# A change to a kernel

A Trainium2 kernel in raw Bass. Each change is traced through the code before it is run; then its result is given, and at the end why.

## The inputs

From the reference program:

~~~python
kernel_name = 'mk_seq_postln_d4_jaxref_r8_66d21c'
~~~

The reference program's inputs, by name, type and shape:

~~~text
L0_attn_tokens: float32 [8, 256, 128]
L0_attn_norm_w: float32 [128]
L0_attn_a: float32 [16, 64, 64]
L0_attn_b: float32 [16, 8, 64]
L0_attn_c: float32 [16, 64, 8]
L0_attn_skip: float32 [16, 8]
L0_attn_w_out: float32 [128, 128]
L0_attn_b_out: float32 [128]
L0_ffn_router_w: float32 [8, 128]
L0_ffn_w1: float32 [8, 128, 256]
L0_ffn_w2: float32 [8, 256, 128]
L1_attn_latent_queries: float32 [1, 64, 16, 8]
L1_attn_W_k: float32 [128, 128]
L1_attn_W_v: float32 [128, 128]
L1_attn_W_g: float32 [1024, 128]
L1_attn_W_p: float32 [128, 128]
L1_ffn_gate_w: float32 [64, 128]
L1_ffn_gate_bias: float32 [64]
L1_ffn_eg_w: float32 [64, 64, 128]
L1_ffn_eu_w: float32 [64, 64, 128]
L1_ffn_ed_w: float32 [64, 128, 64]
L1_ffn_sg_w: float32 [128, 128]
L1_ffn_su_w: float32 [128, 128]
L1_ffn_sd_w: float32 [128, 128]
L2_attn_Wq: float32 [128, 128]
L2_attn_Wk: float32 [128, 128]
L2_attn_Wv: float32 [128, 256]
L2_attn_Wg: float32 [128, 256]
L2_attn_Wgk: float32 [128, 4]
L2_attn_bgk: float32 [4]
L2_attn_Wo: float32 [256, 128]
L2_attn_gnorm_w: float32 [64]
L2_ffn_router_w: float32 [160, 128]
L2_ffn_expert_bias: float32 [160]
L2_ffn_w_gate: float32 [160, 64, 128]
L2_ffn_w_down: float32 [160, 128, 64]
L2_ffn_w_gate_shared: float32 [64, 128]
L2_ffn_w_down_shared: float32 [128, 64]
L3_attn_ln1_w: float32 [6, 128]
L3_attn_ln1_b: float32 [6, 128]
L3_attn_wq: float32 [6, 128, 128]
L3_attn_wk: float32 [6, 128, 128]
L3_attn_wv: float32 [6, 128, 128]
L3_attn_wo: float32 [6, 128, 128]
L3_attn_bo: float32 [6, 128]
L3_attn_ln2_w: float32 [6, 128]
L3_attn_ln2_b: float32 [6, 128]
L3_attn_w1: float32 [6, 128, 512]
L3_attn_w2: float32 [6, 512, 128]
L3_ffn_router_prob: float32 [4, 256, 4]
L3_ffn_norm_w: float32 [128]
L3_ffn_norm_b: float32 [128]
L3_ffn_q_w: float32 [128, 128]
L3_ffn_q_b: float32 [128]
L3_ffn_k_w: float32 [128, 128]
L3_ffn_k_b: float32 [128]
L3_ffn_v_w: float32 [128, 128]
L3_ffn_v_b: float32 [128]
L3_ffn_o_w: float32 [128, 128]
L3_ffn_o_b: float32 [128]
~~~

## The kernel

This version passes the check below. Parts that the changes do not touch are left out, as marked.

~~~python
from contextlib import ExitStack
import numpy as np
import concourse.bass as bass
from concourse import mybir
STAGES = '01234567'
F32 = mybir.dt.float32
BF16 = mybir.dt.bfloat16
F16 = mybir.dt.float16
ALU = mybir.AluOpType
ACT = mybir.ActivationFunctionType
AX = mybir.AxisListType
B, T, C = 8, 256, 128
# ... lines 13 to 44 left out
def layernorm_phase(nc, S, src, dst, eps=LN_EPS, gain=None, shift=None, out=None, sync=None, pool=None, ready=None):
# ... lines 46 to 51 left out
    with (nc.sbuf_tensor(f"ln_stat{S.sems.n}", [P, NT, 6], F32) as stats,
# ... lines 53 to 61 left out
        def _(pe):
# ... lines 63 to 67 left out
            if out is None:
# ... lines 69 to 74 left out
        def _(dve):
# ... lines 76 to 93 left out
            def normalise(g):
                for i in range(4 * g, 4 * g + 4):
                    last = nc.vector.tensor_scalar(rows[:, i, :], ps[:, g, i % 4 * C:(i % 4 + 1) * C], mv[:, i, 0:1],
                                                   rstd[:, i:i + 1], ALU.subtract, ALU.mult)
# ... lines 98 to 106 left out
            if out is None:
                for g in range(G + 1):
# ... lines 109 to 112 left out
                    if g > 0:
                        cut = slice((g - 1) * QW, g * QW)
                        dve.wait_ge(high_s, g)
                        nc.vector.tensor_tensor(S.x_lo[:, cut], dst[:, cut], S.x_hi[:, cut], ALU.subtract)
        @block.scalar
        def _(act):
# ... lines 119 to 128 left out
            if ready is not None:
                act.wait_ge(*ready)
            if out is None:
                for g in range(G):
                    act.wait_ge(back, g + 1)
                    q = dst[:, g * QW:(g + 1) * QW]
                    if gain is None:
# ... lines 136 to 139 left out
        def _(engine):
            if pool is not None:
                pool(engine)
        @block.sync
        def _(sp):
            if sync is not None:
                sync(sp)
            if out is not None:
# ... lines 148 to 152 left out
def l0_attn(nc, S, A):
# ... lines 154 to 158 left out
    with ExitStack() as ctx:
# ... lines 160 to 243 left out
        def _(pool):
# ... lines 245 to 247 left out
            nc.gpsimd.tensor_tensor(b_s[32:64], b_w[32:64], b_s[32:64], ALU.subtract).then_inc(b_s_done, 1)
# ... lines 249 to 252 left out
            nc.gpsimd.tensor_tensor(c_lo, c_w[:], c_hi, ALU.subtract).then_inc(c_done, 1)
# ... lines 254 to 368 left out
        def _(dve):
# ... lines 370 to 384 left out
            def xn_low(g):
                dve.wait_ge(xn_s, g + 1)
                nc.vector.tensor_tensor(by_parity(xn_lo, g), by_time(xnT, g), by_parity(xn_hi, g), ALU.subtract)\
# ... lines 388 to 392 left out
            nc.vector.tensor_tensor(at_lo, a_t[:], at_hi, ALU.subtract).then_inc(atlo_s, 1)
# ... lines 394 to 400 left out
            for t in range(T):
                for g in range(2):
                    dve.wait_ge(full_done[g], t + 1)
                    cut = slice(g * W, (g + 1) * W)
                    nc.vector.tensor_tensor(s_lo[:, t % (2 * K), cut], s_full[:, g, t % 2, :],
                                            s_hi[:, t % (2 * K), cut], ALU.subtract).then_inc(lo_done[g], 1)
# ... lines 407 to 416 left out
class Router:
    def __init__(self, nc, S, ctx, tag, E, EX, rows, w_router, top_k, score, weigh, bias=None, groups=None):
        def sb(name, shape, dt=F32):
            return ctx.enter_context(nc.sbuf_tensor(f"{tag}_{name}", shape, dt))
        self.nc, self.S, self.E, self.EX, self.rows, self.w_router, self.top_k = nc, S, E, EX, rows, w_router, top_k
# ... lines 422 to 441 left out
    def sync(self, sp):
        sp.dma_start(self.wr[:], self.w_router).then_inc(self.got, 16)
        if self.bias is not None:
            sp.dma_start(self.bias_sb[:], self.bias).then_inc(self.got, 16)
    def tensor(self, pe, seed):
        nc, ps, E = self.nc, self.S.psum, self.E
        pe.wait_ge(self.got, 16 if self.bias is None else 32)
# ... lines 449 to 496 left out
    def vector(self, dve):
# ... lines 498 to 516 left out
        def scores(h):
            half = self.halves[h]
            wide = self.bias_sb[:].unsqueeze(1).broadcast_to([P, NT // 2, E])
            if self.bias is not None:
# ... lines 521 to 543 left out
        def weights(h):
# ... lines 545 to 548 left out
            if self.weigh == "softmax":
                choose(h, sc, E, top_k, TAKEN, self.replaced)
                nc.vector.tensor_tensor(chosen, self.replaced[:, half, 0:E], values, ALU.not_equal)
                nc.vector.tensor_tensor(raw[:, half, :], values, self.top[:, half, 0:1].broadcast_to([P, NT // 2, E]),
                                        ALU.subtract).then_inc(self.biased, 1)
# ... lines 554 to 557 left out
            else:
                choose(h, sc, E, top_k, 0.0, self.replaced)
                nc.vector.tensor_tensor(chosen, values, self.replaced[:, half, 0:E], ALU.subtract)
# ... lines 561 to 575 left out
def experts_phase(nc, S, ctx, tag, weights, halves, func, gated, UB, route):
# ... lines 577 to 620 left out
    with nc.Block(no_gpsimd_drain=True) as block:
# ... lines 622 to 641 left out
        def _(pool):
            if halves:
                nc.gpsimd.memset(comb[:, 0, :], 1.0).then_inc(comb_got[0], 16)
            def low(at, k):
                pool.wait_ge(hi_done, at(k // NQ, NQ, k % NQ + 1))
                nc.gpsimd.tensor_tensor(hw_lo[:, k % HB, :], weighted(k), hw_hi[:, k % HB, :], ALU.subtract)\
                    .then_inc(lo_pool, 1)
            def body(at, turn, first):
                for s in range(UB):
# ... lines 651 to 656 left out
                    nc.gpsimd.tensor_tensor(w_lo[:, s, :], stage[:, s, :], w_hi[:, s, :], ALU.subtract)\
# ... lines 658 to 665 left out
        def _(pe):
            route.tensor(pe, open_sums)
            def product(out, cols, s, n):
                cut = slice(n * QW, (n + 1) * QW)
                for a, b in ((w_hi, x_hi), (w_hi, x_lo), (w_lo, x_hi)):
                    last = nc.tensor.matmul(out, a[:, s, cols], b[:, cut], start=(a is w_hi and b is x_hi),
                                            stop=(a is w_lo))
# ... lines 673 to 725 left out
        def _(dve):
            route.vector(dve)
            def low(at, k):
                dve.wait_ge(hi_done, at(k // NQ, NQ, k % NQ + 1))
                nc.vector.tensor_tensor(hw_lo[:, k % HB, :], weighted(k), hw_hi[:, k % HB, :], ALU.subtract)\
# ... lines 731 to 774 left out
def wait(eng, sem, j, k, unroll=2):
    if not isinstance(j, int):
        eng.wait_ge(sem, j * unroll + k)
    elif k > 0:
        eng.wait_ge(sem, k)
def split_on(dve, sem, count, hi, lo, full):
    nc = dve.bass
    nc.vector.tensor_copy(hi, full).then_inc(sem, 1)
    dve.wait_ge(sem, count)
    return nc.vector.tensor_tensor(lo, full, hi, ALU.subtract)
# ... lines 785 to 789 left out
def l1_attn(nc, S, A):
# ... lines 791 to 797 left out
    with (nc.sbuf_tensor("la_w", [P, WN], F32) as w,
# ... lines 799 to 817 left out
        with (nc.sbuf_tensor("la_kc", [P, 2, 512], F32) as kc,
# ... lines 819 to 852 left out
            def _(dve):
# ... lines 854 to 877 left out
                for b in range(B):
                    dve.wait_ge(v_high, b + 1)
                    for n in range(NCH):
                        r = slice(n * L, (n + 1) * L)
                        last = nc.vector.tensor_tensor(v_lo[r, b, :, n, 0:2 * D],
                                                       ps[r, 4 + b % 4, 0:P].rearrange("p (c d) -> p c d", c=NP),
                                                       v_hi[r, b, :, n, 0:2 * D], ALU.subtract)
# ... lines 885 to 887 left out
        with (nc.sbuf_tensor("lb_mx", [P, 2, NP * NCH], F32) as mx,
# ... lines 889 to 942 left out
            def _(dve):
                def step(j, k):
                    if live(j, k, B):
# ... lines 946 to 951 left out
                        nc.vector.tensor_tensor(z[:, q, :].rearrange("p (c n) -> p c n", n=L), s4,
                                                mx[:, q, :].unsqueeze(2).broadcast_to([P, NP * NCH, L]), ALU.subtract)\
                            .then_inc(sub_s, 1)
                    if live(j, k - 1, B):
                        q = (k - 1) % 2
                        wait(dve, t_hi, j, k)
                        nc.vector.tensor_tensor(pt_lo[:, q, :], turned, pt_hi[:, q, :], ALU.subtract).then_inc(t_lo, 1)
                    if live(j, k - 2, B):
# ... lines 960 to 977 left out
                        nc.vector.tensor_tensor(lo, o[:, :, 1, :], hi, ALU.subtract).then_inc(at_s, 1)
# ... lines 979 to 984 left out
        with (nc.sbuf_tensor("lc_mx", [P, 2, H], F32) as mx,
# ... lines 986 to 1040 left out
            def _(dve):
                def step(j, k):
                    if live(j, k, NT):
# ... lines 1044 to 1049 left out
                        nc.vector.tensor_tensor(z[:, q, :].rearrange("p (c n) -> p c n", n=L), g3,
                                                mx[:, q, :].unsqueeze(2).broadcast_to([P, H, L]), ALU.subtract)\
                            .then_inc(sub_s, 1)
                    if live(j, k - 1, NT):
                        q = (k - 1) % 2
                        wait(dve, t_hi, j, k)
                        nc.vector.tensor_tensor(et_lo[:, q, :], turned, et_hi[:, q, :], ALU.subtract).then_inc(t_lo, 1)
# ... lines 1057 to 1085 left out
def l2_attn(nc, S, A):
    H, DK, DV = 4, 32, 64
    HV = H * DV
    TB = T // P
# ... lines 1090 to 1092 left out
    with ExitStack() as ctx:
# ... lines 1094 to 1117 left out
        with (nc.sbuf_tensor("lg_w", [P, WN], F32) as w,
# ... lines 1119 to 1185 left out
            def _(dve):
# ... lines 1187 to 1191 left out
                for n in range(NQ):
                    cut = slice(n * QW, (n + 1) * QW)
                    dve.wait_ge(qk_hi, n + 1)
                    for h in range(H):
                        r = slice(h * DK, (h + 1) * DK)
                        nc.vector.tensor_tensor(q_lo[r, h, cut], ps[r, n, :], q_hi[r, h, cut], ALU.subtract)
                    nc.vector.tensor_tensor(k_lo[:, cut], ps[:, 4 + n, :], k_hi[:, cut], ALU.subtract).then_inc(qk_lo, 1)
                for i in range(NT):
# ... lines 1200 to 1202 left out
                    nc.vector.tensor_tensor(v_lo[:, i, :], ps[:, a, 0:HV], v_hi[:, i, :], ALU.subtract).then_inc(v_done, 1)
# ... lines 1204 to 1210 left out
                nc.vector.tensor_tensor(z[:], z[:], lg[:], ALU.subtract).then_inc(log_s, 1)
# ... lines 1212 to 1222 left out
        with (nc.sbuf_tensor("lh_dec", [P, 2, PAIRS], F32) as dec,
# ... lines 1224 to 1282 left out
            def _(dve):
                def step(j, k):
                    if live(j, k, B * H):
# ... lines 1286 to 1288 left out
                        for a, (lo, hi) in enumerate(((0, T), (T, PAIRS))):
                            mine = G[:, a, bass.ds(seq, 1), h:h + 1].rearrange("p b h -> p (b h)")
                            last = nc.vector.tensor_scalar(dec[:, k % 2, lo:hi], ps[:, k % 2, lo:hi], mine, 0.0,
                                                           ALU.subtract, ALU.min)
# ... lines 1293 to 1300 left out
                    if live(j, k - 2, B * H):
                        wait(dve, hi_s, j, k - 1, U)
                        nc.vector.tensor_tensor(at_lo[:, (k - 2) % 4, :], at[:, k % 2, :], at_hi[:, (k - 2) % 4, :],
                                                ALU.subtract).then_inc(lo_s, 1)
# ... lines 1305 to 1315 left out
        with (nc.sbuf_tensor("li_sd", [P, NT, H], F32) as sd,
# ... lines 1317 to 1327 left out
            def _(dve):
# ... lines 1329 to 1336 left out
                for n in range(NQ):
                    dve.wait_ge(t_hi, n + 1)
                    nc.vector.tensor_tensor(on_lo[:, n], ps[:, 2 * (n % 2):2 * (n % 2) + 2, :], on_hi[:, n],
                                            ALU.subtract).then_inc(t_lo, 1)
# ... lines 1341 to 1362 left out
def l3_attn(nc, S, A):
    DEPTH = A["lj_w"].shape[0]
    H, DH, FF = 8, 16, 4
# ... lines 1366 to 1371 left out
    with ExitStack() as ctx:
# ... lines 1373 to 1381 left out
        q, qm, qs, qr = sb("lj_q", [P, NT * H, DH]), sb("lj_qm", [P, NT * H]), sb("lj_qs", [P, NT * H]), sb("lj_qr", [P, NT * H])
# ... lines 1383 to 1441 left out
        def _(pool):
            def split(layer, n):
# ... lines 1444 to 1450 left out
                nc.gpsimd.tensor_tensor(w_lo[:, layer % 2, run], w[:, layer % 2, run], w_hi[:, layer % 2, run],
                                        ALU.subtract).then_inc(w_split, 1)
            for n in range(3):
                split(0, n)
            for g, layer, step in turns():
                at = norm_at(layer, step, "lo")
                if at and 0 <= at[1] - at[0] < DEPTH:
# ... lines 1458 to 1461 left out
                    nc.gpsimd.tensor_tensor(x_lo[:, cut(g)], y[:, cut(g)], x_hi[:, cut(g)], ALU.subtract)\
# ... lines 1463 to 1465 left out
                if g == 0 and step == STEP["mixlo"]:
                    pool.wait_ge(mix_high, layer + 1)
                    nc.gpsimd.tensor_tensor(mix_lo[:], mix[:], mix_hi[:], ALU.subtract).then_inc(mix_low, 1)
                if step == STEP["qmul"]:
                    run = cut(g, HG)
                    pool.wait_ge(q_rec, nth(layer, g))
                    nc.gpsimd.tensor_tensor(q[:, run, :], q[:, run, :], qr[:, run].unsqueeze(2).broadcast_to([P, HG, DH]),
# ... lines 1473 to 1577 left out
        def _(act):
            nc.scalar.preload_act_table_set("natural_log_exp_and_others")
# ... lines 1580 to 1638 left out
        def _(dve):
            dve.wait_ge(got, 32)
            for g, layer, step in turns():
# ... lines 1642 to 1658 left out
                if layer < DEPTH and step == STEP["bnm"]:
                    dve.wait_ge(in_rstd[1], nth(layer + 1, g))
                    for i in range(4 * g, 4 * g + 4):
                        last = nc.vector.tensor_scalar(rows[:, cut(i, C)], top[:, i % 4 * C:(i % 4 + 1) * C], mv[:, i, 0:1],
                                                       rstd[:, i:i + 1], ALU.subtract, ALU.mult)
# ... lines 1664 to 1670 left out
                if step == STEP["qsub"]:
                    heads, run = low.rearrange("p (g d) -> p g d", d=DH), cut(g, HG)
# ... lines 1673 to 1675 left out
                    nc.vector.tensor_tensor(q[:, run, :], heads, qm[:, run].unsqueeze(2).broadcast_to([P, HG, DH]),
                                            ALU.subtract).then_inc(q_sub, 1)
                if step == STEP["qsum"]:
                    run = cut(g, HG)
                    dve.wait_ge(q_exp, nth(layer, g))
                    nc.vector.tensor_reduce(qs[:, run], q[:, run, :], AX.X, ALU.add).then_inc(q_sum, 1)
                    dve.wait_ge(q_sum, nth(layer, g))
                    nc.vector.reciprocal(qr[:, run], qs[:, run]).then_inc(q_rec, 1)
                if step == STEP["own"]:
                    dve.wait_ge(k_exp, nth(layer, g))
                    nc.vector.reciprocal(k_rec[:, pair], k_sum[:, pair]).then_inc(k_recs, 1)
                    dve.wait_ge(c_up, nth(layer, g))
                    nc.vector.tensor_tensor(c[:, cut(g, 2 * P)].rearrange("p (b d) -> p b d", b=2),
                                            top[:, 0:2 * P].rearrange("p (b d) -> p b d", b=2),
                                            own[:].unsqueeze(1).broadcast_to([P, 2, P]), ALU.mult).then_inc(c_on, 1)
                if step == STEP["cw"]:
                    dve.wait_ge(k_recs, nth(layer, g))
                    dve.wait_ge(w_up, nth(layer, g))
                    nc.vector.tensor_tensor(cw[:, cut(g, 2 * P)].rearrange("p (b d) -> p b d", b=2),
                                            top[:, 2 * P:4 * P].rearrange("p (b d) -> p b d", b=2),
                                            k_rec[:, pair].unsqueeze(2).broadcast_to([P, 2, P]), ALU.mult).then_inc(w_on, 1)
                if step == STEP["xa"]:
                    dve.wait_ge(y_up, nth(layer, g))
                    nc.vector.scalar_tensor_tensor(out=xT[:, cut(g)], in0=low, scalar=cols[:, layer, 2:3],
                                                   in1=(xT if layer else x0)[:, cut(g)], op0=ALU.add, op1=ALU.add)\
                        .then_inc(x_att, 1)
                for k in range(FF):
                    if step == STEP[f"l{k}"]:
                        dve.wait_ge(h_high[k], nth(layer, g))
                        nc.vector.scalar_tensor_tensor(out=h_lo[:, g, k, :], in0=low, scalar=0.0, in1=h_hi[:, g, k, :],
                                                       op0=ALU.max, op1=ALU.subtract).then_inc(h_low[k], 1)
                if step == STEP["xf"]:
                    dve.wait_ge(down, nth(layer, g))
                    if layer == DEPTH - 1:
                        dve.wait_ge(x_both, nth(0, g))
                    nc.vector.scalar_tensor_tensor(out=xT[:, cut(g)], in0=top, scalar=1.0 - SLOPE,
                                                   in1=(x0 if layer == DEPTH - 1 else xT)[:, cut(g)],
                                                   op0=ALU.mult, op1=ALU.add).then_inc(x_ffn, 1)
def l3_ffn(nc, S, A):
    H, DH, E = 8, 16, 4
    HG, QT = H // 4, T // E
    TB = T // P
    W32 = 32
    SC = C ** -0.5
    ps = S.psum
    WT = (2 * HG + 1) * E + 5
    WN = WT * P
    QUADS = B * HG
    PAIRS = 2 * QUADS
    with ExitStack() as ctx:
        def sb(name, shape, dt=F32):
            return ctx.enter_context(nc.sbuf_tensor(name, shape, dt))
        w = sb("lq_w", [P, WN])
        w_hi, w_lo = sb("lq_whi", [P, WN], F16), sb("lq_wlo", [P, WN], F16)
        cols, v_b, sel = sb("lq_cols", [P, 2 + 2 * HG + E]), sb("lq_vb", [P, P]), sb("lq_sel", [P, P])
        ones = sb("lq_ones", [P, P], BF16)
        x2 = sb("lq_x2", [P, N])
        q_hi, q_lo, k_hi, k_lo = (sb(f"lq_{n}", [P, 2, HG, 2 * T], F16) for n in ("qhi", "qlo", "khi", "klo"))
        v = sb("lq_v", [P, 2, 2 * TB, H, W32])
        neg = sb("lq_neg", [P, 2, 4, TB])
        neg_parts = sb("lq_negparts", [P, 2, TB, 4, W32], BF16)
        neg_rows = sb("lq_negrows", [P, 2, T], BF16)
        e = sb("lq_e", [P, 4, 2, TB, T])
        u_sb = sb("lq_u", [P, 2, HG, T])
        logs, rec, o = sb("lq_logs", [P, HG * T]), sb("lq_rec", [P, HG * T]), sb("lq_o", [P, HG * T])
        o_hi, o_lo = sb("lq_ohi", [P, HG * T], F16), sb("lq_olo", [P, HG * T], F16)
        cols_got, w_got, rest_got, w_hi_s, w_lo_s = S.sems.new("lq_cols_got", "lq_w_got", "lq_rest_got", "lq_w_hi", "lq_w_lo")
        def load(sp):
            sp.dma_start(cols[:], A["lq_cols"]).then_inc(cols_got, 16)
            sp.dma_start(w[:], A["lq_w"]).then_inc(w_got, 16)
            sp.dma_start(v_b[:], A["lq_vb"]).then_inc(rest_got, 16)
            sp.dma_start(sel[:], A["lq_sel"]).then_inc(rest_got, 16)
            sp.wait_ge(rest_got, 32)
        def split(pool):
            nc.gpsimd.memset(v[:], 0.0)
            nc.gpsimd.memset(ones[:], 1.0)
            nc.gpsimd.memset(neg_parts[:], 0.0)
            pool.wait_ge(cols_got, 16)
            for n in range(E):
                c = 2 + 2 * HG + n
                quarter = [t[:].rearrange("p (b n t) -> p n b t", b=B, n=E)[:, n] for t in (x2, S.xT)]
                nc.gpsimd.tensor_scalar(quarter[0], quarter[1], 2.0, cols[:, c:c + 1], ALU.mult, ALU.add)
            pool.wait_ge(w_got, 16)
# ... lines 1759 to 1766 stand in the diff
        q_up, k_up, v_up, q_hi_s, k_hi_s, q_lo_s, k_lo_s, v_s, s_up, max_s, neg_hi_s, neg_s, neg_up, neg_on, t_up, exp_s = \
            S.sems.new(*(f"lq_{n}" for n in (
                "q_up", "k_up", "v_up", "q_hi", "k_hi", "q_lo", "k_lo", "v_on", "s_up", "max", "neg_hi", "neg", "neg_up",
                "neg_on", "t_up", "exp")))
        u_up, u_on, sums_up, logs_s, rec_s, o_s, o_hi_s, o_lo_s, y_up, y_on = S.sems.new(*(f"lq_{n}" for n in (
            "u_up", "u_on", "sums_up", "logs", "rec", "o", "o_hi", "o_lo", "y_up", "y_on")))
        block = ctx.enter_context(nc.Block(no_gpsimd_drain=True))
        STEPS = PAIRS + 12
        FILLS = {1: ("q", 0), 2: ("k", 0), 3: ("q", 1), 5: ("k", 1), 6: ("v", 0), 7: ("v", 1)}
        FIRST_BANK = {1: 4, 2: 5, 3: 6, 5: 7, 6: 2, 7: 3}
        def wait(eng, sem, count):
            if count > 0:
                eng.wait_ge(sem, count)
        def fills(s):
            if s == -1:
                return [(0, kind, n, FIRST_BANK[at]) for at, (kind, n) in FILLS.items()]
            m = s // 8 + 1
            if s >= 0 and s % 8 in FILLS and m < B // 2:
                return [(m, *FILLS[s % 8], 6)]
            return []
        def pair(p):
            return p if 0 <= p < PAIRS else None
        def quad(s, lag):
            n = (s - lag) // 2
            return n if (s - lag) % 2 == 0 and 0 <= n < QUADS else None
        def batch(s, lag):
            b = (s - lag) // 4
            return b if (s - lag) % 4 == 0 and 0 <= b < B else None
        def heads(p):
            b, a, r = p // 4, p % 4 // 2, p % 2 * 2
            return b, a, [slice(W32 * n, W32 * n + W32) for n in (r, r + 1)]
        def by_quarter(t):
            return t.rearrange("p (b n t) -> p n b t", b=2, n=E)
        @block.tensor
        def _(pe):
            free = {6: (None, 0), 7: (None, 0)}
            def claim(bank, sem, count):
                if bank in free:
                    before, seen = free[bank]
                    if before is not None:
                        pe.wait_ge(before, seen)
                    free[bank] = (sem, count)
            def project(m, kind, n, bank):
                x = [t[:, m * 2 * T:(m + 1) * 2 * T] for t in (S.x_hi, S.x_lo)]
                if kind == "v":
                    claim(bank, v_s, 2 * m + n + 1)
                    for i in range(TB):
                        at = (2 * HG * E + 2 * i) * P
                        last = products(nc, ps[:, bank, i * T:(i + 1) * T],
                                        [t[:, n * T + i * P:n * T + (i + 1) * P] for t in x],
                                        (w_hi[:, at:at + 2 * P], w_lo[:, at:at + 2 * P]))
                    last.then_inc(v_up, 1)
                else:
                    claim(bank, q_lo_s if kind == "q" else k_lo_s, 2 * m + n + 1)
                    for i in range(E):
                        last = products(nc, by_quarter(ps[:, bank, :])[:, i], weight(((kind == "k") * E + i) * HG + n),
                                        [by_quarter(t)[:, i] for t in x])
                    last.then_inc(q_up if kind == "q" else k_up, 1)
            def score_rounds(p):
                b, a, rows = heads(p)
                m, t0 = b // 2 % 2, b % 2 * T
                bank = p % 2 * 2
                out = []
                for i in range(TB):
                    for left, right in ((q_hi, k_hi), (q_hi, k_lo), (q_lo, k_hi)):
                        out.append([(ps[:, bank + j, i * T:(i + 1) * T], left[r, m, a, t0 + i * P:t0 + (i + 1) * P],
                                     right[r, m, a, t0:t0 + T], left is q_hi and right is k_hi, left is q_lo)
                                    for j, r in enumerate(rows)])
                return out
            def turned_rounds(p):
                b, a, rows = heads(p)
                m, t0 = b // 2 % 2, b % 2 * T
                out = []
                for c in range(TB):
                    for left, right in ((k_hi, q_hi), (k_hi, q_lo), (k_lo, q_hi)):
                        out.append([(ps[:, 4 + j, c * T:(c + 1) * T], left[r, m, a, t0 + c * P:t0 + (c + 1) * P],
                                     right[r, m, a, t0:t0 + T], left is k_hi and right is q_hi, False)
                                    for j, r in enumerate(rows)])
                    out.append([(ps[:, 4 + j, c * T:(c + 1) * T], ones[r.start:r.start + 2, :],
                                 neg_rows[r.start:r.start + 2, p // 2 % 2, :], False, True) for j, r in enumerate(rows)])
                return out
            for s in range(-1, STEPS):
                score, turn = pair(s), pair(s - 3)
                scores, turneds = [], []
                if score is not None:
                    b, a, _ = heads(score)
                    if score % 2 == 0 and b % 2 == 0:
                        pe.wait_ge(q_lo_s, 2 * (b // 2) + a + 1)
                        pe.wait_ge(k_lo_s, 2 * (b // 2) + a + 1)
                    if score == 1:
                        pe.wait_ge(v_s, 2)
                    wait(pe, max_s, score - 1)
                    scores = score_rounds(score)
                if turn is not None:
                    pe.wait_ge(neg_on, turn // 2 + 1)
                    wait(pe, exp_s, turn)
                    turneds = turned_rounds(turn)
                for n in range(max(len(scores), len(turneds))):
                    for out, left, right, first, last in (scores[n] if n < len(scores) else []):
                        s_last = nc.tensor.matmul(out, left, right, start=first, stop=last)
                    for out, left, right, first, last in (turneds[n] if n < len(turneds) else []):
                        t_last = nc.tensor.matmul(out, left, right, start=first, stop=last)
                    if scores and n == len(scores) - 1:
                        s_last.then_inc(s_up, 1)
                    if turneds and n == len(turneds) - 1:
                        t_last.then_inc(t_up, 1)
                if (b := batch(s, 8)) is not None:
                    pe.wait_ge(u_on, 2 * b + 2)
                    claim(6, logs_s, b + 1)
                    nc.tensor.matmul(ps[:, 6, :], sel[:], u_sb[:, b % 2].rearrange("p a t -> p (a t)"), start=True, stop=True)\
                        .then_inc(sums_up, 1)
                if (n := quad(s, 2)) is not None:
                    pe.wait_ge(neg_s, n + 1)
                    for i in range(TB):
                        last = nc.tensor.transpose(ps[:, 2, :].bitcast(BF16)[:, i * P:(i + 1) * P],
                                                   neg_parts[:, n % 2, i].rearrange("p r n -> p (r n)"), S.identb[:])
                    last.then_inc(neg_up, 1)
                if (n := quad(s, 5)) is not None:
                    b, a = n // HG, n % HG
                    pe.wait_ge(exp_s, 2 * n + 2)
                    pe.wait_ge(v_s, b + 1)
                    claim(7, u_on, n + 1)
                    for c in range(TB):
                        for r in range(4):
                            last = nc.tensor.matmul(ps[W32 * r:W32 * (r + 1), 7, 0:T], v[:, b // 2 % 2, b % 2 * TB + c, 4 * a + r, :],
                                                    e[:, (2 * n + r // 2) % 4, r % 2, c, :], start=(c == 0), stop=(c == TB - 1))
                    last.then_inc(u_up, 1)
                for m, kind, n, bank in fills(s):
                    project(m, kind, n, bank)
                if (b := batch(s, 10)) is not None:
                    pe.wait_ge(o_lo_s, b + 1)
                    claim(7, y_on, b + 1)
                    at = (2 * HG + 1) * E
                    for n in range(E):
                        for a in range(HG if n == 0 else 1):
                            cut = slice(a * T + n * QT, a * T + (n + 1) * QT)
                            last = products(nc, ps[:, 7, T + n * QT:T + (n + 1) * QT], weight(at), (o_hi[:, cut], o_lo[:, cut]),
                                            first=(a == 0), last=(n > 0 or a == HG - 1))
                            at += 1
# ... lines 1906 to 1911 stand in the diff
                    wait(act, u_up, p // 2 - 1)
                    nc.scalar.activation(e[:, p % 4].rearrange("p h c t -> p (h c t)"),
                                         ps[:, 4:6, :].rearrange("p h t -> p (h t)"), ACT.Exp, scale=SC).then_inc(exp_s, 1)
                if (n := quad(s, 2)) is not None:
                    act.wait_ge(neg_up, n + 1)
                    nc.scalar.activation(neg_rows[:, n % 2, :], ps[:, 2, :].bitcast(BF16)[:, 0:T], ACT.Copy).then_inc(neg_on, 1)
                if (n := quad(s, 5)) is not None:
                    act.wait_ge(u_up, n + 1)
                    wait(act, o_s, n // HG - 1)
                    nc.scalar.activation(u_sb[:, n // HG % 2, n % HG], ps[:, 7, 0:T], ACT.Copy).then_inc(u_on, 1)
                if (b := batch(s, 8)) is not None:
                    act.wait_ge(sums_up, b + 1)
                    nc.scalar.activation(logs[:], ps[:, 6, :], ACT.Ln).then_inc(logs_s, 1)
                    act.wait_ge(logs_s, b + 1)
                    wait(act, o_s, b)
                    nc.scalar.activation(rec[:], logs[:], ACT.Exp, scale=-1.0).then_inc(rec_s, 1)
                if (b := batch(s, 9)) is not None:
                    act.wait_ge(o_s, b + 1)
                    wait(act, y_up, b)
                    nc.scalar.activation(o_hi[:], o[:], ACT.Copy).then_inc(o_hi_s, 1)
                for m, kind, n, bank in fills(s):
                    if kind == "q":
                        act.wait_ge(q_up, 2 * m + n + 1)
                        c = 2 + n
                        nc.scalar.activation(q_hi[:, m % 2, n], ps[:, bank, :], ACT.Identity, bias=cols[:, c:c + 1])\
                            .then_inc(q_hi_s, 1)
                    if kind == "k":
                        act.wait_ge(k_up, 2 * m + n + 1)
                        c = 2 + HG + n
                        nc.scalar.activation(k_hi[:, m % 2, n], ps[:, bank, :], ACT.Identity, bias=cols[:, c:c + 1])\
                            .then_inc(k_hi_s, 1)
# ... lines 1943 to 1956 stand in the diff
                    nc.gpsimd.tensor_tensor(o[:], u_sb[:, b % 2].rearrange("p a t -> p (a t)"), rec[:], ALU.mult).then_inc(o_s, 1)
                if (b := batch(s, 9)) is not None:
                    pool.wait_ge(o_hi_s, b + 1)
                    nc.gpsimd.tensor_tensor(o_lo[:], o[:], o_hi[:], ALU.subtract).then_inc(o_lo_s, 1)
        @block.vector
        def _(dve):
            for s in range(-1, STEPS):
# ... lines 1964 to 1973 stand in the diff
                        c = 2 + n
                        nc.vector.scalar_tensor_tensor(out=q_lo[:, m % 2, n], in0=ps[:, bank, :], scalar=cols[:, c:c + 1],
                                                       in1=q_hi[:, m % 2, n], op0=ALU.add, op1=ALU.subtract).then_inc(q_lo_s, 1)
                    elif kind == "k":
                        dve.wait_ge(k_hi_s, 2 * m + n + 1)
                        c = 2 + HG + n
                        nc.vector.scalar_tensor_tensor(out=k_lo[:, m % 2, n], in0=ps[:, bank, :], scalar=cols[:, c:c + 1],
                                                       in1=k_hi[:, m % 2, n], op0=ALU.add, op1=ALU.subtract).then_inc(k_lo_s, 1)
                    else:
                        dve.wait_ge(v_up, 2 * m + n + 1)
                        for half in range(2):
                            r = slice(half * QT, (half + 1) * QT)
                            src = ps[r, bank, :].rearrange("p (i m) -> p i m", i=TB)[:, :, half * P:(half + 1) * P]
                            last = nc.vector.tensor_tensor(
                                v[r, m % 2, n * TB:(n + 1) * TB, :, 0:DH], src.rearrange("p i (h d) -> p i h d", d=DH),
                                v_b[r].rearrange("p (h d) -> p h d", d=DH).unsqueeze(1).broadcast_to([QT, TB, H, DH]), ALU.add)
                        last.then_inc(v_s, 1)
                if (b := batch(s, 10)) is not None:
                    cut = slice(b * T, (b + 1) * T)
                    dve.wait_ge(y_up, b + 1)
                    nc.vector.tensor_tensor(S.rT[:, cut], ps[:, 7, T:2 * T], x2[:, cut], ALU.add).then_inc(y_on, 1)
def build(nc, A, out):
    S = State()
    S.sems = Sems(nc)
    S.eps = [1e-5, 1e-4, 1.0]
    with (nc.psum_tensor("ps", [P, 8, 512], F32) as ps,
          nc.sbuf_tensor("xT", [P, N], F32) as xT,
          nc.sbuf_tensor("rT", [P, N], F32) as rT,
          nc.sbuf_tensor("x_hi", [P, N], F16) as x_hi,
          nc.sbuf_tensor("x_lo", [P, N], F16) as x_lo,
          nc.sbuf_tensor("ident", [P, P], F32) as ident,
          nc.sbuf_tensor("identb", [P, P], BF16) as identb,
          nc.sbuf_tensor("epsilons", [P, 3], F32) as epsilons):
        S.psum, S.xT, S.rT, S.ident, S.identb, S.epsilons = ps, xT, rT, ident, identb, epsilons
        S.x_hi, S.x_lo = x_hi, x_lo
        S.eps_ap = lambda e: epsilons[:, S.eps.index(e):S.eps.index(e) + 1]
        S.one = S.eps_ap(1.0)
        stages = [l0_attn, l0_ffn, l1_attn, l1_ffn, l2_attn, l2_ffn, l3_attn, l3_ffn]
        for k in STAGES:
            stages[int(k)](nc, S, A)
            if k not in "56":
                layernorm_phase(nc, S, rT, xT, out=out if k == STAGES[-1] else None)
            if k != STAGES[-1]:
                S.sems.give_back()
def layout(I):
    bf16 = mybir.dt.np(BF16)
    L = {}
    f = np.float32
    L["c_ident"] = np.eye(P, dtype=f)
    L["c_identb"] = np.eye(P, dtype=bf16)
    tokens = I["L0_attn_tokens"].reshape(B, 4, 2, 16, 2, C)
    L["L0_attn_rows"] = tokens.transpose(1, 4, 2, 3, 0, 5).reshape(NT, P, C)
    a = np.zeros((2, 64, 8, 2, 64), f)
    b = np.zeros((4, 8, 8, 2, 64), f)
    c = np.zeros((2, 64, 8, 16, 8), f)
    for h in range(16):
        a[h % 2, :, h // 2, h % 2, :] = I["L0_attn_a"][h]
        b[h % 4, :, h // 2, h % 2, :] = I["L0_attn_b"][h]
        c[h % 2, :, h // 2, h, :] = I["L0_attn_c"][h]
    L["L0_attn_a"] = a.reshape(P, 8, P)
    L["L0_attn_b"] = np.concatenate(3 * [b.reshape(32, 8, P)])
    L["L0_attn_c"] = c.reshape(P, 8, P)
    L["L0_attn_w_out"] = I["L0_attn_w_out"].T
    L["L0_attn_cols"] = np.stack([I["L0_attn_norm_w"], I["L0_attn_skip"].reshape(-1), I["L0_attn_b_out"]], axis=1)
    w1 = I["L0_ffn_w1"].reshape(8, P, 2, P).transpose(0, 2, 1, 3).reshape(16, P, P)
    w2 = I["L0_ffn_w2"].reshape(16, P, P)
    L["m0_w"] = np.concatenate([w1, w2], axis=2)
    L["m0_router"] = I["L0_ffn_router_w"].T
    def ups(w):
        return w.reshape(-1, 2, 64, P).transpose(0, 3, 2, 1).reshape(-1, P, P)
    def downs(w):
        return w.reshape(-1, 2, P, 64).transpose(0, 3, 1, 2).reshape(-1, P, P)
    eg = np.concatenate([I["L1_ffn_sg_w"], I["L1_ffn_eg_w"].reshape(-1, P)])
    eu = np.concatenate([I["L1_ffn_su_w"], I["L1_ffn_eu_w"].reshape(-1, P)])
    sd = I["L1_ffn_sd_w"].reshape(P, 2, 64).transpose(1, 0, 2)
    ed = np.concatenate([sd, I["L1_ffn_ed_w"]])
    L["m1_w"] = np.concatenate([ups(eg), ups(eu), downs(ed)], axis=2)
    L["m1_router"] = I["L1_ffn_gate_w"].T
    L["m1_bias"] = np.repeat(I["L1_ffn_gate_bias"][None], P, axis=0)
    z = np.zeros((64, P), f)
# ... lines 2054 to 2123 left out
    I = {k: np.asarray(v) for k, v in inputs.items()}
# ... lines 2125 to 2137 left out
~~~

## The check

Each version is built for the chip and then run in the instruction-level simulator with its race detector on. The run must end, and the outputs must be finite and agree with the reference within bounds. A version can fail by a data race, a semaphore race, a deadlock, NaN or inf, wrong values, a read of memory that it has not written, or a refusal by the build. The simulator fills memory that was never written with NaN and refuses most reads of bytes that still belong to an earlier tile. The race detector takes semaphore waits and drains, with what follows from them, as order. Queue order serves between TensorE's matmuls and transposes, except in the row-tile case below; on another engine it does not order a compute instruction's write after an earlier compute instruction's read, whatever the distance. It also counts as data races, when nothing orders them, two engines on one PSUM bank and 32-partition quadrant, reads included; two matmuls from different row tiles of one tiling mode into one bank and quadrant; and two Pool instructions in which different Q7 cores both read or both write the same 16 partitions, the cores being counted from each operand's start partition. A wait on an engine's compute instruction covers its earlier compute instructions. Most reads of SBUF or PSUM bytes last written under another tensor's name are refused, padding included.

## Change 1, to the kernel above

~~~diff
--- before.py
+++ after.py
@@ -1759,8 +1759,9 @@
             nc.gpsimd.tensor_copy(w_hi[:], w[:]).then_inc(w_hi_s, 1)
             pool.wait_ge(w_hi_s, 1)
             nc.gpsimd.tensor_tensor(w_lo[:], w[:], w_hi[:], ALU.subtract).then_inc(w_lo_s, 1)
-            nc.gpsimd.memset(v[:, :, :, :, DH:DH + 1], 1.0)
+            nc.gpsimd.memset(v[:, :, :, :, DH:DH + 1], 1.0).then_inc(w_hi_s, 1)
             pool.wait_ge(w_lo_s, 1)
+            pool.wait_ge(w_hi_s, 2)
         layernorm_phase(nc, S, S.xT, S.rT, gain=cols[:, 0:1], shift=cols[:, 1:2], sync=load, pool=split, ready=(cols_got, 16))
         def weight(n):
             return w_hi[:, n * P:(n + 1) * P], w_lo[:, n * P:(n + 1) * P]
@@ -1906,6 +1907,7 @@
                     last.then_inc(y_up, 1)
         @block.scalar
         def _(act):
+            nc.scalar.preload_act_table_set("natural_log_exp_and_others")
             for s in range(-1, STEPS):
                 if (p := pair(s - 3)) is not None:
                     act.wait_ge(t_up, p + 1)
@@ -1943,14 +1945,6 @@
         @block.gpsimd
         def _(pool):
             for s in range(-1, STEPS):
-                if (n := quad(s, 2)) is not None:
-                    pool.wait_ge(max_s, 2 * n + 2)
-                    wait(pool, neg_up, n - 1)
-                    full = neg[:, n % 2].rearrange("p r i -> p i r")
-                    nc.gpsimd.tensor_copy(neg_parts[:, n % 2, :, :, 0], full).then_inc(neg_hi_s, 1)
-                    pool.wait_ge(neg_hi_s, n + 1)
-                    nc.gpsimd.tensor_tensor(neg_parts[:, n % 2, :, :, 1], full, neg_parts[:, n % 2, :, :, 0], ALU.subtract)\
-                        .then_inc(neg_s, 1)
                 if (b := batch(s, 8)) is not None:
                     pool.wait_ge(rec_s, b + 1)
                     wait(pool, o_hi_s, b)
@@ -1964,10 +1958,18 @@
                 if (p := pair(s)) is not None:
                     bank = p % 2 * 2
                     dve.wait_ge(s_up, p + 1)
-                    wait(dve, neg_s, p // 2 - 1)
                     nc.vector.tensor_reduce(neg[:, p // 2 % 2, bank:bank + 2].rearrange("p h i -> p (h i)"),
                                             ps[:, bank:bank + 2, :].rearrange("p h (i n) -> p (h i) n", i=TB), AX.X, ALU.max,
                                             negate=True).then_inc(max_s, 1)
+                    if p % 2:
+                        n = p // 2
+                        full = neg[:, n % 2].rearrange("p r i -> p i r")
+                        dve.wait_ge(max_s, p + 1)
+                        wait(dve, neg_up, n - 1)
+                        nc.vector.tensor_copy(neg_parts[:, n % 2, :, :, 0], full).then_inc(neg_hi_s, 1)
+                        dve.wait_ge(neg_hi_s, n + 1)
+                        nc.vector.tensor_tensor(neg_parts[:, n % 2, :, :, 1], full, neg_parts[:, n % 2, :, :, 0], ALU.subtract)\
+                            .then_inc(neg_s, 1)
                 for m, kind, n, bank in fills(s):
                     if kind == "q":
                         dve.wait_ge(q_hi_s, 2 * m + n + 1)
~~~

### Trace

1. The diff, hunk by hunk.
- Hunk 1, `split(pool)`: the memset of `v[..., DH:DH + 1]` gains `.then_inc(w_hi_s, 1)`, and `pool.wait_ge(w_hi_s, 2)` follows the `w_lo_s` wait. Touches `v`, `w_hi_s`.
- Hunk 2, ScalarE block: a table preload before the loop. No buffer, no semaphore.
- Hunk 3, Pool block: the split of `neg` into `neg_parts` is removed, with its waits on `max_s`, `neg_up`, `neg_hi_s` and its increments of `neg_hi_s`, `neg_s`.
- Hunk 4, DVE block: `wait(dve, neg_s, p // 2 - 1)` is removed; after each odd p the split runs on DVE. Touches `neg`, `neg_parts`, `max_s`, `neg_up`, `neg_hi_s`, `neg_s`.

2. Constants: HG = 2, TB = 2, QUADS = 16, PAIRS = 32, STEPS = 44. `quad(s, 2)` gives n at s = 2n + 2. The moved split runs at s = p = 2n + 1.

3. Hunk 1: can `pool.wait_ge(w_hi_s, 1)` now be met by the memset? The memset is issued behind that wait on the same queue, so only the copy can bring the value to 1. The wait for 2 needs both increments. No other printed line waits on `w_hi_s`. The count closes at 2.

4. Write after write on `v`: `memset(v[:], 0.0)` precedes the copy, the wait for `w_hi_s` 1 covers earlier Pool instructions, and the memset of ones follows that wait. The final wait for 2 now covers the last memset too; before, the last wait covered only the subtract. This hunk adds order only.

5. Hunk 2: the call has the same text as the printed line in `l3_attn`. The Trainium skill, page "ScalarE: Activation LUTs", lists that set as holding exp and ln, with cheap functions such as copy and identity in every set. The block uses Exp, Ln, Copy, Identity, all within the set. The instruction has no memory operand.

6. Hunk 3, waits that go: `max_s` 2n + 2, `neg_up` n − 1, `neg_hi_s` n + 1. On DVE, `max_s` p + 1 with p = 2n + 1 is 2n + 2; the other two are the same numbers. Did the remaining Pool work rely on them? The `o` product reads `u_sb` and `rec` behind `rec_s` b + 1, an Act instruction later than the `u_on` copies for n = 2b, 2b + 1 (s = 4b + 5, 4b + 7, before 4b + 8). `o_lo` is written behind `o_hi_s` b + 1, and Act waits `y_up` b before that copy, so the PE's reads of `o_lo` for b − 1 are over. The `o` write waits `o_hi_s` b; the Pool read of `o` for b − 1 is the `o_lo` subtract.

7. Is that Pool read of `o` (b − 1, s = 4b + 5) ordered before the Pool write of `o` (b, s = 4b + 8)? Queue order does not serve. The write waits `rec_s` b + 1, behind `sums_up` b + 1, the PE matmul at s = 4b + 8. The PE passed `pe.wait_ge(o_lo_s, b)` at `batch(s, 10)` for b − 1, s = 4b + 6, earlier in its queue. The chain `o_lo_s` → `sums_up` → `rec_s` holds without the removed lines. One or two Pool lines between the hunks are left out.

8. Hunk 4, read of `neg`. For n = 0: reduces p = 0 and p = 1 fill slot 0, heads 0:2 and 2:4; `max_s` reaches 2; the copy waits for 2. For n = 15: p = 31, wait 32, total increments 32. The same-engine read after write has its wait.

9. Removed wait on `neg_s`. The reduce at p = 2n + 4 rewrites slot n % 2 of `neg`, which the copy and subtract of n read. DVE queue order does not order this write. Between them, at p = 2n + 3, stand `dve.wait_ge(max_s, 2n + 4)` and `dve.wait_ge(neg_hi_s, n + 2)`. Both name DVE instructions issued after subtract n, and a wait on an engine's compute instruction covers its earlier compute instructions. Case n = 0: subtract at s = 1; at s = 3 waits `max_s` 4 and `neg_hi_s` 2; reduce p = 4 writes slot 0, heads 0:2, at s = 4. Reduce p = 5 comes later still. Case n = 13: subtract at p = 27, waits at p = 29, rewrite at p = 30. Ordered throughout.

10. `neg_parts` against the PE. Transposes n wait `neg_s` n + 1, raised by the subtract, which covers the copy. The rewrite of slot n % 2 waits `neg_up` n − 1, the transposes of n − 2, the last readers of that slot: n = 2 waits 1, n = 15 waits 14; n = 0 and 1 have no earlier reader. DVE's own earlier read of column 0 (subtract n − 2) is covered by the `max_s` wait.

11. First write of `neg_parts`. Columns 2:32 come from `nc.gpsimd.memset(neg_parts[:], 0.0)` under the same name, in the layernorm block; columns 0 and 1 are now overwritten by DVE. The memset is covered on Pool by the `w_hi_s` waits. The block ending in `layernorm_phase` is left out. In the printed lines DVE writes `v` and the PE reads `w_hi`, `ones` with no wait on any Pool semaphore, so the block boundary is the only link from `split` to this block, and `neg_parts` crosses it after a completed wait.

12. Deadlock? DVE at s = 2n + 1 waits `neg_up` n − 1, raised at PE step 2n − 2, which needs `neg_s` n − 1 from DVE step 2n − 3. PE step 2n + 2 needs `neg_s` n + 1 from DVE step 2n + 1, before that step's fills. PE score p waits `max_s` p − 1, from DVE step p − 2. All new waits point to earlier steps. Totals: `neg_hi_s` and `neg_s` 16 each, one incrementing engine each.

13. Does earlier `neg_s` loosen PSUM bank 2? Transposes n write bank 2, read by reduce p = 2n + 1. `neg_s` n + 1 still follows `max_s` 2n + 2, so that reduce is complete. Scores p = 2n + 3 overwrite bank 2 behind `pe.wait_ge(neg_on, turn // 2 + 1)` with turn = 2n, value n + 1, so Act's copy is done. Reduce 2n + 3 follows `s_up`. The new DVE instructions touch SBUF only.

14. Legality. Copy: fp32 `[P, 2, 4]` in, bf16 out with step 32 elements; subtract: two SBUF inputs, both from partition 0, so no quadrant mismatch. Column 1 starts 2 bytes past a 4-byte boundary; the Trainium skill, page "SBUF — State Buffer", requires only element-size alignment. The subtract reads column 0 and writes column 1, disjoint bytes. Values: hi and lo sum to the negated maximum within bf16 residual, and the shift is common to numerator and denominator of the softmax.

15. Forecast. No step found a fault. The riskiest access is the reduce rewriting `neg[:, p // 2 % 2]` without the `neg_s` wait, closed by `dve.wait_ge(max_s, p + 1)` one odd trip later. The remaining doubt is the unseen block boundary of step 11. A pass is expected.

Verdict before the run: it passes the check (chance of passing: 90 in 100).

### Result

The version passed the check. It also gave the right result on a Trainium2 chip.

## Why change 1 passed

A near version failed with a data race:

~~~text
RaceCondition: Single-core race (core 0)
READ(lq_v) without proper synchronization with prior op WRITE(lq_v) which is Pool instruction #450, but this READ is only synchronized with Pool instructions through #449.
Prior Instruction I-23612 :  PL Memset out=[dt.float32@lq_v_set+16:[[2048, 128], [32, 64]]] mode=Const constant=1065353216 
Current Instruction I-23885 :  PE Matmult wait:S[lq_k_lo_347]>=2 out=[dt.float32@ps_set+3584:[[4096, 32], [1, 256]]] in=[dt.float32@lq_e_set:[[4096, 128], [1, 256]], dt.float32@lq_v_set:[[2048, 128], [1, 32]]] start_tensor_calc=True stop_tensor_calc=False tile_size=(128, 32) tile_position=(0, 0) 
~~~

From that version to this one:

~~~diff
--- before.py
+++ after.py
@@ -1760,6 +1760,7 @@
             pool.wait_ge(w_hi_s, 1)
             nc.gpsimd.tensor_tensor(w_lo[:], w[:], w_hi[:], ALU.subtract).then_inc(w_lo_s, 1)
-            nc.gpsimd.memset(v[:, :, :, :, DH:DH + 1], 1.0)
+            nc.gpsimd.memset(v[:, :, :, :, DH:DH + 1], 1.0).then_inc(w_hi_s, 1)
             pool.wait_ge(w_lo_s, 1)
+            pool.wait_ge(w_hi_s, 2)
         layernorm_phase(nc, S, S.xT, S.rT, gain=cols[:, 0:1], shift=cols[:, 1:2], sync=load, pool=split, ready=(cols_got, 16))
         def weight(n):
~~~

The weakest place was the last Pool write of `split`, the memset of ones into `v[:, :, :, :, DH:DH + 1]`. `split` runs in the block of `layernorm_phase`, whose opening and end are left out, and the PE matmul that reads `v` in the next block waits on no semaphore that `split` raises. By the check's rule, a wait on an engine's compute instruction covers that one and its earlier compute instructions, not its later ones. `pool.wait_ge(w_lo_s, 1)` names the subtract, which precedes the memset.

The near version shows the gap: READ(lq_v) by I-23885 is synchronized with Pool only through #449, while the memset I-23612 is #450. This version gives the memset `.then_inc(w_hi_s, 1)` and ends `split` with `pool.wait_ge(w_hi_s, 2)`, so Pool leaves that phase with #450 complete.

The original kernel had the same unguarded memset. There the PE waited on `neg_s`, raised by a later Pool subtract, at step 2, before the first read of `v` at step 5. Moving the split to DVE makes `neg_s` a DVE increment. The PE's first wait on a Pool semaphore is then `o_lo_s` at step 10, too late. That chain is read from the code; no run isolates it.

The other risk, the reduce rewriting `neg` without the `neg_s` wait, is closed by `dve.wait_ge(max_s, p + 1)` on the odd trip between.

The trace in hindsight. Steps 4 and 9 carried the forecast, but step 4, true in itself, says only that the hunk "adds order only"; the near run shows that this order is required. Step 6 listed the removed Pool waits and missed the removed increment: `neg_s` from Pool was what ordered the PE's read of `v` after the memset.

Step 11 is false in "the PE reads `w_hi`, `ones` with no wait on any Pool semaphore": at step 10 it reads `w_hi` through `weight(at)` behind `pe.wait_ge(o_lo_s, b + 1)`, a Pool increment; the claim holds only for the earlier reads.

Two smaller sentences are false, without effect on the forecast. Step 7 says that Pool lines between the hunks are left out, but the line after hunk 3 is the printed `o` product, so the main block's Pool code is shown whole. Step 12 says "All new waits point to earlier steps", but `dve.wait_ge(max_s, p + 1)` and `dve.wait_ge(neg_hi_s, n + 1)` name DVE instructions of the same step, issued just before them.

Step 11 rested on the left-out block ending. The message settles that doubt: the boundary passes on Pool instructions that a wait covered, and not later ones.

To carry over. When work moves off an engine, list the increments that move with it and ask which earlier writes of that engine other engines were ordered behind only through them. Where a block boundary does not drain Pool, check that a wait covers Pool's last write before it.
